# A change to a kernel

A Trainium2 kernel in raw Bass. Each change is traced through the code before it is run; then its result is given, and at the end why.

## The inputs

From the reference program:

~~~python
kernel_name = 'mk_early_fusion_embed_d1_tok_img1024_r4_98c23c'
~~~

The reference program's inputs, by name, type and shape:

~~~text
x: float32 [8, 3, 96, 96]
x_txt: int32 [8, 128]
mask_BS_i1_0: int32 [8, 128]
L0_tok_W: float32 [256, 768]
L0_tok_b: float32 [256]
L0_tok_cls_token: float32 [1, 1, 256]
L0_tok_pos_embedding: float32 [1, 37, 256]
L0_txt_token_W: float32 [30522, 256]
L0_txt_pos_W: float32 [128, 256]
L0_txt_type_W: float32 [2, 256]
L0_txt_ln_w: float32 [256]
L0_txt_ln_b: float32 [256]
L0_attn_Wq: float32 [256, 256]
L0_attn_bq: float32 [256]
L0_attn_Wk: float32 [256, 256]
L0_attn_bk: float32 [256]
L0_attn_Wv: float32 [256, 256]
L0_attn_bv: float32 [256]
L0_attn_Wo: float32 [256, 256]
L0_attn_bo: float32 [256]
L0_ffn_W1: float32 [4, 256, 1024]
L0_ffn_b1: float32 [4, 1024]
L0_ffn_W2: float32 [4, 1024, 256]
L0_ffn_b2: float32 [4, 256]
L0_ffn_Wg: float32 [256, 4]
L0_ffn_bg: float32 [4]
~~~

## The kernel

This version passes the check below. Parts that the changes do not touch are left out, as marked.

~~~python
import numpy as np
import concourse.bass as bass
from concourse import mybir
from contextlib import ExitStack
f32 = mybir.dt.float32
f16 = mybir.dt.float16
bf16 = mybir.dt.bfloat16
i32 = mybir.dt.int32
u32 = mybir.dt.uint32
ALU = mybir.AluOpType
ACT = mybir.ActivationFunctionType
AX = mybir.AxisListType
B, TXT, PATCHES = 8, 128, 36
IMG = PATCHES + 1
T = IMG + TXT
D, HEADS, HD = 256, 16, 16
ROT = HD // 2
PDIM = 768
FF, NE = 1024, 4
VOCAB = 30522
P = 128
K2 = D // P
KP = PDIM // P
KF = FF // P
GRP = 4
Q2 = T - P
QB = 64
QB0 = T - QB
IPB = 3
IT = -(-B // IPB)
TILES = B + IT
CAP = 14
assert CAP == (B * T + NE * (P - 1)) // P
NJ = CAP
NONE = 1 << 20
WS = 64.0
EPS = 1e-5
LNP = float(np.log(1024.0))
SC = 1.0 / np.sqrt(np.float32(HD))
TG = 4
CH = 3
HC2 = 8
PH = HEADS // K2
def img_rows(i):
    n = min(IPB, B - IPB * i)
    return n, n * IMG
class Steps:
    LEAD = 4
    def __init__(self, sem, names, by=1):
        self.sem, self.names, self.by = sem, list(names), by
        self.head = self.LEAD * len(self.names) * by
    def at(self, r, name=None):
        k = len(self.names) if name is None else self.names.index(name) + 1
        return r * (len(self.names) * self.by) + (k * self.by + self.head)
def program(nc, tok_tab, patches, w_patch, base_pos, base_add, pos_txt, ids, types, w_small, cols, rows_b,
            w_exp, c_f32, c_bits, out):
    ctx = ExitStack()
    with ctx:
        def sb(name, shape, dt):
            return ctx.enter_context(nc.sbuf_tensor(name, shape, dt))
        def sem(name):
            return ctx.enter_context(nc.semaphore(name))
        def steps(name, names, by=1):
            return Steps(sem(name), names.split(), by)
# ... lines 65 to 82 left out
        before = cb[:, CB["before"]:CB["before"] + P]
# ... lines 84 to 89 left out
        yo = [shared[:, (4 + i) * D:(5 + i) * D] for i in range(2)]
        res = shared[:, 6 * D:(6 + NJ) * D].rearrange("p (j n) -> p j n", j=NJ)
        wst = [shared[:, i * K2 * FF:(i + 1) * K2 * FF] for i in range(2)]
        kz = [shared[:, kz_at + i * HEADS * T // 2:kz_at + (i + 1) * HEADS * T // 2].bitcast(f16)
              .rearrange("p (h n) -> p h n", h=HEADS) for i in range(2)]
        wp = wst[0][:, 0:KP * D].rearrange("p (k n) -> p k n", k=KP)
        xp = wst[1][:, 0:KP * B * IMG].rearrange("p (k n) -> p k n", k=KP)
        wsm = shared[:, kz_at:kz_at + W_SMALL]
        wsh = sb("wsh", [P, W_SMALL], f16)
        wsl = sb("wsl", [P, W_SMALL], f16)
        def small(w, base, width):
            return w[:, base:base + K2 * width].rearrange("p (k n) -> p k n", k=K2)
        col = sb("col", [P, COLS], f32)
        bqk64 = sb("bqk64", [P, 4], f32)
        rb = sb("rb", [P, ROWS], f32)
        def row(name, n=1):
            return rb[:, RB[name]:RB[name] + n * D]
        WN = K2 * FF
        assert WN == KF * D and 2 * NE == B
        SEG = WN // P
        whl = sb("whl", [P, SEG, 2, 2 * NE * P], f16)
        ids_sb = sb("ids_sb", [P, B], i32)
        types_i = sb("types_i", [P, B], i32)
        types_f = sb("types_f", [P, B], f32)
        lnp = sb("lnp", [P, 1], f32)
        gelu_first = sb("gelu_first", [P, 1], f32)
        neghalf = sb("neghalf", [P, 4], f32)
        h_txt = sb("h_txt", [P, B, D], f32)
        h_img = sb("h_img", [P, IT, D], f32)
        base1 = sb("base1", [P, D], f32)
        base2 = sb("base2", [P, D], f32)
        x1 = sb("x1", [P, IT, D], f32)
        x1flat = x1[:, :, :].rearrange("p i n -> p (i n)")
        yn = x1flat[:, 0:K2 * T].rearrange("p (k n) -> p k n", k=K2)
        rden = x1flat[:, K2 * T:2 * K2 * T]
        xT = sb("xT", [P, 2, K2, B, T], f16)
        st_txt = sb("st_txt", [P, 2, B, 6], f32)
# ... lines 127 to 193 left out
        gh = [o[:, 0:FF].rearrange("p (k n) -> p k n", k=KF) for o in old]
        gl = [o[:, FF:2 * FF].rearrange("p (k n) -> p k n", k=KF) for o in old]
        xs = [o[:, 2 * FF:2 * FF + 2 * D].rearrange("p (a k n) -> p a k n", a=2, k=K2) for o in old]
        gf = junk[:, :, :].rearrange("p e n -> p (e n)").rearrange("p (k n) -> p k n", k=KF)
        bank = [ctx.enter_context(nc.psum_tensor(f"bank{i}", [P, 512], f32)) for i in range(8)]
        bQ, bK, bV, bM, bS, bY = bank[0], bank[1], bank[2], bank[3:5], bank[5:7], bank[7]
        scr = [nc.dram_tensor(f"scr{i}", (2, 2, P // GRP, GRP, T), f16, kind="Internal").ap() for i in range(2)]
        tokrows = nc.dram_tensor("tokrows", (B * T, 2 * D), f32, kind="Internal").ap()
# ... lines 202 to 249 left out
        wlo = steps("wlo", "l0 l1")
        total_ps, rank_ps, rows_ps = sem("total_ps"), sem("rank_ps"), sem("rows_ps")
        sort = Steps(sem("sort"), SORT_STEPS)
        sort.head = 0
        gat = [sem(f"gat{i}") for i in range(2)]
        idg, ids_out = steps("idg", "c"), steps("ids_out", "c")
        hbs = steps("hbs", "b")
        xtp = steps("xtp", "t")
        xsh = steps("xsh", "h")
        xsl = steps("xsl", "l")
        l1 = steps("l1", "a b")
        gel = steps("gel", " ".join(f"g{i}" for i in range(KF)))
        gsp_h = steps("gsp_h", "a b")
        gsp_l = steps("gsp_l", "a b")
        l2 = steps("l2", "o")
        yok = steps("yok", "l o")
        osc = [sem(f"osc{i}") for i in range(2)]
        chunks = [("d0", 0, HC2), ("d1", HC2, HC2)] + [(f"c{c}", CH * c, min(CH, HEADS - CH * c))
                                                       for c in range(-(-HEADS // CH))]
        head_at = [K2 * j + PH * k + u for k in range(K2) for u in range(2) for j in range(P // 32)]
        LANES_A = 8
        SCR = 64
        STK = 64
        block = ctx.enter_context(nc.Block())
        @block.sync
        def _(sp):
            for i in range(2):
                sp.sem_inc(stk_in[i], STK * Steps.LEAD)
            for i in range(3):
                sp.sem_inc(store[i], 16 * Steps.LEAD)
            sp.dma_start(ids_sb[:, :], ids).then_inc(ld_ids, 16)
# ... lines 281 to 296 left out
            def w_load(n, par):
                sp.dma_start(wst[par], w_exp[bass.ds(n, 1), :, :].rearrange("e p n -> (e p) n")).then_inc(ld_w[par], 16)
            sp.wait_ge(emb_ps, 1)
            w_load(0, 0)
            w_load(1, 1)
            def unstack(b, par, half):
                sp.wait_ge(rope.sem, rope.at(b, "lo"))
                sp.sem_inc(spare, 1)
                sp.wait_ge(rope_hi.sem, rope_hi.at(b))
                sp.wait_ge(stk_in[par], STK * Steps.LEAD + half * STK)
                sp.sem_inc(spare, 1)
                for w in range(2):
                    for a in range(2):
                        sp.dma_start(scr[par][w, a].rearrange("p g n -> g p n"), parts[par][:, a, w, :])\
                            .then_inc(scr_w[par], 16)
            def stack(b, par, half):
                sp.wait_ge(scr_w[par], half * SCR + SCR)
                sp.wait_ge(sps.sem, sps.at(b - 2))
                sp.sem_inc(spare, 1)
                for a in range(2):
                    sp.dma_start(stk[par][64 * a:64 * a + 64, 0, :, :].rearrange("p g n -> p (g n)"),
                                 scr[par][0, a].rearrange("p g n -> p (g n)").unsqueeze(0)
                                 .to_broadcast([2, 32, GRP * T])).then_inc(stk_in[par], 16)
                    sp.dma_start(stk[par][64 * a:64 * a + 64, 1, :, :].rearrange("p g n -> p (g n)"),
                                 scr[par][1].rearrange("c p g n -> (c p) (g n)")).then_inc(stk_in[par], 16)
            def keep(b, buf):
                sp.wait_ge(fin[0].sem, fin[0].at(b, "x"))
                sp.sem_inc(spare, 1)
                sp.dma_start(tokrows[bass.ds(b * T + IMG, TXT), :], rows[buf][:, :]).then_inc(store[buf], 16)
            def keep_img(i):
                n, m = img_rows(i)
                sp.wait_ge(fin[1].sem, fin[1].at(i, "x"))
                for j in range(n):
                    sp.dma_start(tokrows[(IPB * i + j) * T:(IPB * i + j) * T + IMG, :],
                                 rows[2][j * IMG:(j + 1) * IMG, :]).then_inc(store[2], 16)
            def weights(t, par):
                sp.wait_ge(wlo.sem, wlo.at(t))
                sp.sem_inc(spare, 1)
                w_load(t + 2, par)
# ... lines 336 to 361 left out
        def _(pool):
# ... lines 363 to 365 left out
            for b in range(B):
                pool.indirect_dma_start(h_txt[:, b, :], None, tok_tab,
                                        bass.IndirectOffsetOnAxis(ids_sb[:, b:b + 1], 0)).then_inc(te_in[b // TG], 16)
            pool.memset(neghalf[:, :], -0.5)
            for i in range(2):
# ... lines 371 to 386 left out
            def group(x, g):
                return x[:, TG * g:TG * g + TG]
            def inverse_std_txt(u, g):
                st = (txt_a, txt_b)[u]
                pool.wait_ge(st.sem, st.at(g, "v"))
                pool.tensor_tensor(group(rs_txt[:, u, :], g), group(ve_txt[:, u, :], g), neghalf[:, 0:TG], ALU.pow)\
                    .then_inc(txt_rs[u].sem, 1)
            def bias_txt(g):
                pool.wait_ge(ld_ln, 16)
                pool.wait_ge(txt_w.sem, txt_w.at(g))
                h = group(h_txt[:, :, :], g)
                pool.tensor_tensor(h, h, row("ln_b").unsqueeze(1).to_broadcast([P, TG, D]), ALU.add)\
                    .then_inc(txt_bias.sem, 1)
# ... lines 400 to 405 left out
            def w_small_low(c):
                pool.wait_ge(wsplit_a, 2)
                pool.tensor_tensor(wsl[:, c], wsm[:, c], wsh[:, c], ALU.subtract).then_inc(wsplit_p, 1)
            inverse_std_txt(1, 0)
            w_small_low(slice(0, K2 * 4 * P))
# ... lines 411 to 418 left out
            for i in range(IT):
                n, m = img_rows(i)
                pool.tensor_tensor(h_img[0:m, i, :], h_img[0:m, i, :], row("bo")[0:m, :], ALU.add).then_inc(img_rs, 1)
            def image_columns(b):
                pool.wait_ge(yt_hi.sem, yt_hi.at(b))
                pool.wait_ge(yt_lo.sem, yt_lo.at(b))
                pool.tensor_copy(yTi[:, :, bass.ds(b, 1), :].rearrange("p a b n -> p a (b n)"),
                                 yT[:, :, :, 0:IMG].rearrange("p a k n -> p (a k) n")).then_inc(yti.sem, 1)
            def inverse_std(r, u):
                pool.wait_ge(fin[u].sem, fin[u].at(r, "m"))
                pool.sem_inc(spare, 1)
                pool.tensor_scalar(gve[u][:, :], gmv[u][:, 1:2], EPS, None, ALU.add).then_inc(fin_rs[u].sem, 1)
                pool.wait_ge(fin_rs[u].sem, fin_rs[u].at(r, "e"))
                pool.tensor_tensor(grs[u][:, :], gve[u][:, :], neghalf[:, 0:1], ALU.pow).then_inc(fin_rs[u].sem, 1)
            def w_low(n, par, k):
                c = k * WN // 2
                pool.wait_ge(w64.sem, w64.at(n, f"h{k}"))
                hi, lo = (whl[:, k * SEG // 2:(k + 1) * SEG // 2, a, bass.ds(n * P, P)] for a in range(2))
                pool.tensor_tensor(lo, wst[par][:, c:c + WN // 2].rearrange("p (s m) -> p s m", m=P), hi, ALU.subtract)\
                    .then_inc(wlo.sem, 1)
            def batch(t, par, prev=True, img=None):
                w_low(t, par, 0)
                w_low(t, par, 1)
                if img is not None:
                    inverse_std(img, 1)
                if prev:
                    image_columns(t - 1)
                    inverse_std(t - 1, 0)
            batch(0, 0, prev=False)
            with pool.Fori(0, 2) as i:
                batch(2 * i + 1, 1)
                batch(2 * i + 2, 0)
            batch(5, 1)
            batch(6, 0, img=0)
            batch(7, 1, img=1)
# ... lines 454 to 460 left out
            def gather(j, par):
                pool.tensor_copy(from_ids[par][:, :], from_rows[:, bass.ds(j, 1)]).then_inc(idg.sem, 1)
                pool.wait_ge(idg.sem, idg.at(j - 2))
                pool.sem_inc(spare, 1)
                pool.indirect_dma_start(xg[par][:, :], None, tokrows,
                                        bass.IndirectOffsetOnAxis(from_ids[par][:, :], 0)).then_inc(gat[par], 16)
            def scatter_out(j, par):
                pool.tensor_copy(to_ids[par][:, :], to_rows[:, bass.ds(j, 1)]).then_inc(ids_out.sem, 1)
                pool.wait_ge(ids_out.sem, ids_out.at(j))
                pool.wait_ge(yok.sem, yok.at(j))
                pool.sem_inc(spare, 1)
                pool.indirect_dma_start(out, bass.IndirectOffsetOnAxis(to_ids[par][:, :], 0),
                                        yo[par], None,
                                        bounds_check=B * T - 1, oob_is_err=False).then_inc(osc[par], 16)
            def gather_next(j, par):
                pool.wait_ge(xtp.sem, xtp.at(j - 2))
                pool.wait_ge(hbs.sem, hbs.at(j - 2))
                gather(j, par)
            for j in range(2):
                pool.indirect_dma_start(xg[j][:, :], None, tokrows,
                                        bass.IndirectOffsetOnAxis(from_rows[:, j:j + 1], 0)).then_inc(gat[j], 16)
            pool.wait_ge(sort.sem, sort.at(0, "to_rows"))
            for j in (2, 3):
# ... lines 484 to 497 left out
        def _(act):
            for s in (rope_hi, v_ok, nm_hi, ex, yt_hi, w64, gel):
                act.sem_inc(s.sem, s.head)
            def normalise_txt(u, g):
                act.wait_ge(txt_off[u].sem, txt_off[u].at(g))
                for k in range(TG):
                    b = TG * g + k
                    act.activation(h_txt[:, b, :] if u == 0 else x1t[g][:, k, :], h_txt[:, b, :], ACT.Identity,
                                   bias=off_txt[:, u, b:b + 1], scale=rs_txt[:, u, b:b + 1]).then_inc(txt_n[u].sem, 1)
            def transposed_txt(g):
                for q in range(TG // 2 * g, TG // 2 * (g + 1)):
                    act.wait_ge(tt_ps, q + 1)
                    act.activation(xT[:, 0, :, 2 * q:2 * q + 2, IMG:T],
                                   bank[3 + q][:, :].rearrange("p (k b n) -> p k b n", k=K2, b=2), ACT.Copy)\
                       .then_inc(tt_hi, 1)
            normalise_txt(0, 0)
            act.wait_ge(ld_small, 48)
            act.activation(wsm, wsm, ACT.Copy, scale=WS).then_inc(wsplit_a, 1)
            normalise_txt(0, 1)
            act.wait_ge(wsplit_a, 1)
            act.activation(wsh[:, :], wsm, ACT.Copy).then_inc(wsplit_a, 1)
            act.activation(bqk64[:, :], col[:, 0:4], ACT.Copy, scale=WS).then_inc(wsplit_a, 1)
            normalise_txt(1, 0)
            for i in range(IT):
# ... lines 522 to 528 left out
            def rope_high(b, par, half):
                act.wait_ge(rope.sem, rope.at(b, "rot"))
                if not isinstance(half, int) or half > 0:
                    act.wait_ge(scr_w[par], half * SCR)
                act.activation(parts[par][:, 0, :, :], rot[:, :, :], ACT.Copy).then_inc(rope_hi.sem, 1)
            def v_rows(b, par):
                act.wait_ge(qkv.sem, qkv.at(b, "v"))
                act.wait_ge(yps.sem, yps.at(b - 2))
                act.activation(vv[par][:, :, 0:HD], bV[:, 0:D].rearrange("p (h n) -> p h n", h=HEADS), ACT.Copy,
                               scale=1 / WS).then_inc(v_ok.sem, 1)
                act.activation(vv2[par][0:Q2, :, 0:HD], bV[0:Q2, D:2 * D].rearrange("p (h n) -> p h n", h=HEADS), ACT.Copy,
                               scale=1 / WS).then_inc(v_ok.sem, 1)
            def exps(b, n):
                name, h0, hn = chunks[n]
                act.wait_ge(sps.sem, sps.at(b, name))
                act.wait_ge(yps.sem, yps.at(b - 1))
                m, w, to = (Q2, Q2, pr2) if name[0] == "d" else (P, T, pr)
                act.activation(to[0:m, h0:h0 + hn, :], bS[n % 2][0:m, 0:hn * w].rearrange("p (h n) -> p h n", h=hn),
                               ACT.Exp, bias=lnp[0:m, :], scale=SC).then_inc(ex.sem, 1)
            def turned(b):
                act.wait_ge(ynorm.sem, ynorm.at(b))
                act.wait_ge(wops[0].sem, wops[0].at(b - 1))
                act.wait_ge(yti.sem, yti.at(b - 1))
                for k in range(K2):
                    act.activation(yT[:, 0, k, :], yn[:, k, :], ACT.Identity, bias=col[:, 4 + k:5 + k])\
                       .then_inc(yt_hi.sem, 1)
            def maxima(b, par):
                act.wait_ge(mps.sem, mps.at(b, "t"))
                act.wait_ge(sps.sem, sps.at(b - 2))
                act.activation(nm[par][0:HEADS, :], bM[0][0:HEADS, 0:T], ACT.Copy, scale=-1.0).then_inc(nm_hi.sem, 1)
            def w_scale(n, par, half, k):
                c = slice(k * WN // 2, (k + 1) * WN // 2)
                act.wait_ge(ld_w[par], half * 16 + 16)
                act.activation(wst[par][:, c], wst[par][:, c], ACT.Copy, scale=WS).then_inc(w64.sem, 1)
            def w_high(n, par, k):
                c = k * WN // 2
                act.wait_ge(w64.sem, w64.at(n, f"s{k}"))
                act.activation(whl[:, k * SEG // 2:(k + 1) * SEG // 2, 0, bass.ds(n * P, P)],
                               wst[par][:, c:c + WN // 2].rearrange("p (s m) -> p s m", m=P), ACT.Copy)\
                   .then_inc(w64.sem, 1)
            def batch(t, par, half, prev=True, ahead=2):
                exps(t, 0)
                exps(t, 1)
                if prev:
                    turned(t - 1)
                exps(t, 2)
                if ahead >= 1:
                    w_scale(t + 1, 1 - par, half, 0)
                exps(t, 3)
                if ahead == 2:
                    rope_high(t + 2, par, half + (1 - par))
                exps(t, 4)
                exps(t, 5)
                if ahead >= 1:
                    w_high(t + 1, 1 - par, 0)
                exps(t, 6)
                exps(t, 7)
                if ahead >= 1:
                    maxima(t + 1, 1 - par)
                    w_scale(t + 1, 1 - par, half, 1)
                    w_high(t + 1, 1 - par, 1)
                if ahead == 2:
                    v_rows(t + 2, par)
# ... lines 592 to 610 left out
            def gelus(j):
                e = act.value_load(expert_of[0:1, bass.ds(j, 1)], min_val=0, max_val=NE - 1)
                for n in range(KF):
                    if n % 4 == 0:
                        half = "ab"[n // 4]
                        act.wait_ge(l1.sem, l1.at(j, half))
                        act.wait_ge(gsp_l.sem, gsp_l.at(j - 1, half))
                    act.activation(gf[:, n, :], bank[1 + n // 4][:, (n % 4) * P:(n % 4 + 1) * P], ACT.Gelu,
                                   bias=col[:, bass.ds(e * KF + (6 + n), 1)], scale=1 / WS).then_inc(gel.sem, 1)
            act.wait_ge(sort.sem, sort.at(0, "expert_of"))
            gelus(0)
# ... lines 622 to 626 left out
        def _(dve):
# ... lines 628 to 631 left out
            def group(x, g):
                return x[:, TG * g:TG * g + TG]
            def over_tiles(x):
                return x.unsqueeze(1).to_broadcast([P, TG, D])
# ... lines 636 to 649 left out
            def embed_txt(g):
                dve.wait_ge(te_in[g], 16 * TG)
                for k in range(TG):
                    b = TG * g + k
                    v.scalar_tensor_tensor(h_txt[:, b, :], typd[:, :], types_f[:, b:b + 1], h_txt[:, b, :],
                                           ALU.mult, ALU.add).then_inc(txt_a.sem, 1)
                dve.wait_ge(txt_a.sem, txt_a.at(g, f"e{TG - 1}"))
                h = group(h_txt[:, :, :], g)
                v.tensor_tensor(h, h, over_tiles(ptype[:, :]), ALU.add).then_inc(txt_a.sem, 1)
            def offset_txt(u, g):
                dve.wait_ge(txt_rs[u].sem, txt_rs[u].at(g))
                v.scalar_tensor_tensor(group(off_txt[:, u, :], g), group(mv_txt[:, u, :, 0], g), -1.0,
                                       group(rs_txt[:, u, :], g), ALU.mult, ALU.mult).then_inc(txt_off[u].sem, 1)
            def weigh_txt(g):
                dve.wait_ge(ld_ln, 16)
                dve.wait_ge(txt_n[0].sem, txt_n[0].at(g))
                h = group(h_txt[:, :, :], g)
                v.tensor_tensor(h, h, over_tiles(row("ln_w")), ALU.mult).then_inc(txt_w.sem, 1)
            def transposed_txt(g):
                for q in range(TG // 2 * g, TG // 2 * (g + 1)):
                    dve.wait_ge(tt_hi, q + 1)
                    x = xT[:, :, :, 2 * q:2 * q + 2, IMG:T]
                    v.tensor_tensor(x[:, 1], bank[3 + q][:, :].rearrange("p (k b n) -> p k b n", k=K2, b=2), x[:, 0],
                                    ALU.subtract).then_inc(tt_lo, 1)
            dve.wait_ge(ld_txt, 48)
            v.tensor_copy(types_f[:, :], types_i[:, :]).then_inc(prep, 1)
            v.tensor_tensor(typd[:, :], row("type1"), row("type0"), ALU.subtract).then_inc(prep, 1)
            v.tensor_tensor(ptype[:, :], ptype[:, :], row("type0"), ALU.add).then_inc(prep, 1)
            dve.wait_ge(prep, 3)
# ... lines 679 to 733 left out
            def rope_low(b, par, half):
                dve.wait_ge(rope_hi.sem, rope_hi.at(b))
                if not isinstance(half, int) or half > 0:
                    dve.wait_ge(scr_w[par], half * SCR)
                v.tensor_tensor(parts[par][:, 1, :, :], rot[:, :, :], parts[par][:, 0, :, :], ALU.subtract)\
                 .then_inc(rope.sem, 1)
            def spread(b, par, half):
                dve.wait_ge(stk_in[par], STK * (Steps.LEAD + 1) + half * STK)
                dve.wait_ge(sps.sem, sps.at(b - 2))
                kv = kz[par][:, :, :].rearrange("p (g h) n -> p g h n", g=GRP)
                for h in range(GRP):
                    v.tensor_scalar(kv[:, :, h, :], stk[par][:, 1, :, :], headmask[:, h:h + 1], None, ALU.mult)\
                     .then_inc(kz_ok.sem, 1)
# ... lines 747 to 760 left out
            def maxima_low(b, par):
                dve.wait_ge(nm_hi.sem, nm_hi.at(b))
                dve.wait_ge(sps.sem, sps.at(b - 2))
                v.scalar_tensor_tensor(nm[par][32:32 + HEADS, :], bM[0][0:HEADS, 0:T], -1.0, nm[par][0:HEADS, :],
                                       ALU.mult, ALU.subtract).then_inc(nm_lo.sem, 1)
            def normalise(b):
                dve.wait_ge(yps.sem, yps.at(b))
                v.reciprocal(rden, bK[:, 0:K2 * T]).then_inc(ynorm.sem, 1)
                dve.wait_ge(ynorm.sem, ynorm.at(b, "r"))
                v.tensor_tensor(yn.rearrange("p k n -> p (k n)"), bY[:, 0:K2 * T], rden, ALU.mult)\
                 .then_inc(ynorm.sem, 1)
            def turned(b):
                dve.wait_ge(yt_hi.sem, yt_hi.at(b))
                for k in range(K2):
                    v.scalar_tensor_tensor(yT[:, 1, k, :], yn[:, k, :], col[:, 4 + k:5 + k], yT[:, 0, k, :],
                                           ALU.add, ALU.subtract).then_inc(yt_lo.sem, 1)
            def residual_rows(r, u, buf, bk, kept, residual, m=P):
                dve.wait_ge(wops[u].sem, wops[u].at(r))
                dve.wait_ge(store[buf], kept)
                hr = rows[buf][0:m, D:2 * D]
                v.scalar_tensor_tensor(hr, bk[0:m, 0:D], 1 / WS, residual, ALU.mult, ALU.add).then_inc(fin[u].sem, 1)
            def statistics(r, u, buf, m=P):
                hr = rows[buf][0:m, D:2 * D]
                dve.wait_ge(fin[u].sem, fin[u].at(r, "h"))
                dve.sem_inc(spare, 1)
                v.bn_stats(g6[u][0:m, :], hr).then_inc(fin[u].sem, 1)
                dve.wait_ge(fin[u].sem, fin[u].at(r, "s"))
                dve.wait_ge(fin_rs[u].sem, fin_rs[u].at(r - 1))
                dve.sem_inc(spare, 1)
                v.bn_aggr(gmv[u][0:m, :], g6[u][0:m, :]).then_inc(fin[u].sem, 1)
# ... lines 791 to 806 left out
            def text_rows(b):
                return h_txt[:, bass.ds(b, 1), :].rearrange("p b n -> p (b n)")
            L = Steps.LEAD
            def batch(t, par, half, before, prev=True, ahead=2, img=None):
                if prev:
                    normalise(t - 1)
                if ahead == 2:
                    rotate(t + 2, 0)
                if img is not None:
                    m = img_rows(img)[1]
                    residual_rows(img, 1, 2, bQ, 16 * (L + IPB * img), h_img[0:m, img, :], m)
                    statistics(img, 1, 2, m)
                if prev:
                    turned(t - 1)
                if ahead >= 1:
                    spread(t + 1, 1 - par, before + 1)
                if ahead == 2:
                    rotate(t + 2, 1)
                if img is not None:
                    gate(img, 1, 2, B + img, img_rows(img)[1])
                if ahead >= 1:
                    maxima(t + 1, 0)
                if prev:
                    residual_rows(t - 1, 0, 1 - par, bQ, 16 * L + before * 16, text_rows(t - 1))
                    statistics(t - 1, 0, 1 - par)
                if ahead >= 1:
                    maxima(t + 1, 1)
                if ahead == 2:
                    rope_low(t + 2, par, half + 1)
                if ahead >= 1:
                    maxima(t + 1, 2)
                if ahead >= 1:
                    maxima(t + 1, 3)
                if prev:
                    gate(t - 1, 0, 1 - par, t - 1, parts=(0,))
                if ahead >= 1:
                    maxima_low(t + 1, 1 - par)
                if prev:
                    gate(t - 1, 0, 1 - par, t - 1, parts=(1,))
# ... lines 846 to 878 left out
            def link(ins, name):
                ins.then_inc(sort.sem, 1)
                dve.wait_ge(sort.sem, sort.at(0, name))
            def over_e(x):
                return x.unsqueeze(2).to_broadcast([P, TILES, NE])
            def over_r(x, n):
                return x.unsqueeze(1).to_broadcast([P, TILES, n])
# ... lines 886 to 913 left out
            v.tensor_tensor(id_in_tile[:, :, :], in_tile[:, :, :], rowid.unsqueeze(2).to_broadcast([P, TILES, NJ]),
                            ALU.mult).then_inc(sort.sem, 1)
            for r0, r1 in ((0, LANES_A), (LANES_A, TILES)):
                v.tensor_tensor(in_lane[:, r0:r1, :], lanes.unsqueeze(1).to_broadcast([P, r1 - r0, P]),
# ... lines 918 to 924 left out
            link(v.tensor_reduce(expert_f[:, 0:NJ], behind[:, :, :].rearrange("p e j -> p j e"), AX.X, ALU.add), "expert")
# ... lines 926 to 933 left out
            def expert_x(j, par):
                dve.wait_ge(xtp.sem, xtp.at(j))
                dve.wait_ge(l1.sem, l1.at(j - 2))
                xt = bank[0][:, 0:D].rearrange("p (k n) -> p k n", k=K2)
                v.tensor_copy(xs[par][:, 0, :, :], xt).then_inc(xsh.sem, 1)
                dve.wait_ge(xsh.sem, xsh.at(j))
                v.tensor_tensor(xs[par][:, 1, :, :], xt, xs[par][:, 0, :, :], ALU.subtract).then_inc(xsl.sem, 1)
            def start(j, par, half):
                e = dve.value_load(expert_of[0:1, bass.ds(j, 1)], min_val=0, max_val=NE - 1)
                dve.wait_ge(gat[par], 16 + 16 * half)
                hj = res[:, bass.ds(j, 1), :].rearrange("p j n -> p (j n)")
                v.tensor_tensor(hj, xg[par][:, D:2 * D], rb[:, bass.ds(e * D + RB["b2"], D)], ALU.add).then_inc(hbs.sem, 1)
            def split(j, par):
                for n, half in enumerate("ab"):
                    s = slice(4 * n, 4 * n + 4)
                    dve.wait_ge(gel.sem, gel.at(j, f"g{4 * n + 3}"))
                    dve.wait_ge(l2.sem, l2.at(j - 2))
                    v.tensor_copy(gh[par][:, s, :], gf[:, s, :]).then_inc(gsp_h.sem, 1)
                    dve.wait_ge(gsp_h.sem, gsp_h.at(j, half))
                    v.tensor_tensor(gl[par][:, s, :], gf[:, s, :], gh[par][:, s, :], ALU.subtract).then_inc(gsp_l.sem, 1)
            def result(j, par, half):
                dve.wait_ge(l2.sem, l2.at(j))
                dve.wait_ge(hbs.sem, hbs.at(j))
                if not isinstance(half, int) or half > 0:
                    dve.wait_ge(osc[par], half * 16)
                hj = res[:, bass.ds(j, 1), :].rearrange("p j n -> p (j n)")
                o = bank[5 + par][:, 0:2 * D].rearrange("p (s a m) -> p s a m", s=2, a=2)
                h2, y2 = (x.rearrange("p (s m) -> p s m", s=2) for x in (hj, yo[par]))
                v.scalar_tensor_tensor(h2, o[:, :, 1, :], 1 / WS, h2, ALU.mult, ALU.add).then_inc(yok.sem, 1)
                dve.wait_ge(yok.sem, yok.at(j, "l"))
                v.scalar_tensor_tensor(y2, o[:, :, 0, :], 1 / WS, h2, ALU.mult, ALU.add).then_inc(yok.sem, 1)
            expert_x(0, 0)
            start(0, 0, 0)
            expert_x(1, 1)
            start(1, 1, 0)
            split(0, 0)
            with dve.Fori(0, NJ // 2 - 1) as i:
                for par in (1, 0):
                    j = 2 * i + (2 - par)
                    expert_x(j + 1, 1 - par)
                    split(j, par)
                    start(j + 1, 1 - par, i + 1)
                    result(j - 1, 1 - par, i)
            split(NJ - 1, 1)
            result(NJ - 2, 0, NJ // 2 - 1)
            result(NJ - 1, 1, NJ // 2 - 1)
        @block.tensor
        def _(pe):
# ... lines 982 to 984 left out
            for k in range(KP):
                pe.wait_ge(ld_x[k // 2], 32)
                for i in range(IT):
                    n, m = img_rows(i)
                    last = mm(bank[i][0:m, 0:D], xp[:, k, IPB * i * IMG:IPB * i * IMG + m], wp[:, k, :],
                              start=k == 0, stop=k == KP - 1)
            last.then_inc(emb_ps, 1)
            pe.wait_ge(ld_c, 16)
            for i in range(IT):
                n, m = img_rows(i)
                pe.wait_ge(img, 3 * IT + 3 + i)
                for k in range(K2):
                    last = nc.tensor.transpose(bank[i][:, k * m:(k + 1) * m], x1[0:m, i, k * P:(k + 1) * P],
                                               ident[0:m, 0:m])
                last.then_inc(xt_ps, 1)
            def transpose_txt(g):
                for q in range(TG // 2):
                    for b in range(2):
                        at = 2 * q + b
                        pe.wait_ge(txt_n[1].sem, txt_n[1].at(g, f"n{at}"))
                        for k in range(K2):
                            last = nc.tensor.transpose(bank[3 + TG // 2 * g + q][:, (2 * k + b) * P:(2 * k + b + 1) * P],
                                                       x1t[g][:, at, k * P:(k + 1) * P], ident)
                    last.then_inc(tt_ps, 1)
            qkh, qkl = small(wsh, 0, 4 * P), small(wsl, 0, 4 * P)
            vwh, vwl = small(wsh, K2 * 4 * P, D), small(wsl, K2 * 4 * P, D)
            owh, owl = small(wsh, K2 * (4 * P + D), D), small(wsl, K2 * (4 * P + D), D)
            def project(b, a):
# ... lines 1013 to 1020 left out
                for eo in range(2):
                    m = 2 * a + eo
                    for k in range(K2):
                        for c, (w, x) in enumerate(((qkh, xh), (qkl, xh), (qkh, xl))):
                            last = mm(bk[:, eo * T:(eo + 1) * T], w[:, k, m * P:(m + 1) * P], x[k],
                                      start=k == 0 and c == 0, stop=k == K2 - 1 and c == 2)
                last.then_inc(qkv.sem, 1)
            def project_v(b):
                pe.wait_ge(v_ok.sem, v_ok.at(b - 1))
                for s in range(2):
                    o = bV[:, 0:D] if s == 0 else bV[0:Q2, D:2 * D]
                    for k in range(K2):
                        for c, (a, w) in enumerate(((0, vwh), (0, vwl), (1, vwh))):
                            x = xT[:, a, k, bass.ds(b, 1), (0 if s == 0 else P):(P if s == 0 else T)]\
                                .rearrange("p b n -> p (b n)")
                            last = mm(o, x, w[:, k, :], start=k == 0 and c == 0, stop=k == K2 - 1 and c == 2)
                last.then_inc(qkv.sem, 1)
            def maxima(b, par, g, pairs=(bM,)):
                pe.wait_ge(kz_ok.sem, kz_ok.at(b))
# ... lines 1040 to 1051 left out
                for u in range(2):
                    last = mm(bM[1][QB * u:QB * u + QB, 0:2 * T], stk[par][:, 0, g, QB0:T],
                              kz[par][:, GRP * g + 2 * u:GRP * g + 2 * u + 2, :], start=False, stop=True,
                              skip_group_check=True)
                last.then_inc(mps.sem, 1)
            def maxima_rows(b):
                pe.wait_ge(mx.sem, mx.at(b, "w1"))
                mm(bM[0][0:HEADS, 0:P], mx_a[:, :], ident, start=True, stop=True)
                mm(bM[0][0:HEADS, P:T], mx_w[:, :, :, :].rearrange("p g u e -> p (g u e)"), fold[:, QB - Q2:QB],
                   start=True, stop=True).then_inc(mps.sem, 1)
            def scores(b, par, n):
                name, h0, hn = chunks[n]
# ... lines 1064 to 1081 left out
            def products(b, par, n, ahead):
# ... lines 1083 to 1090 left out
                def pair(x, h):
                    return x[:, HD * (h % 2):HD * (h % 2) + 2 * HD]
                def padded(x, h):
                    at = 2 * HD * h - HD * (h % 2)
                    return x[:, :, :].rearrange("p h n -> p (h n)")[:, at:at + 2 * HD]
# ... lines 1096 to 1103 left out
                if n == len(chunks) - 1:
                    last.then_inc(yps.sem, 1)
            def output(bk, u, at, m=P):
                for k in range(K2):
                    for c, (a, w) in enumerate(((0, owh), (0, owl), (1, owh))):
                        last = mm(bk[0:m, 0:D], at(a, k), w[:, k, :], start=k == 0 and c == 0, stop=k == K2 - 1 and c == 2)
                last.then_inc(wops[u].sem, 1)
            def text_output(b, ahead, img=None):
                pe.wait_ge(yt_lo.sem, yt_lo.at(b))
                if ahead == 2:
                    pe.wait_ge(rope.sem, rope.at(b + 3, "qo"))
                if img is not None:
                    pe.wait_ge(fin[1].sem, fin[1].at(img, "h"))
                pe.wait_ge(fin[0].sem, fin[0].at(b - 1, "h"))
                output(bQ, 0, lambda a, k: yT[:, a, k, IMG:T])
            def image_output(i, bk):
                n, m = img_rows(i)
                pe.wait_ge(yti.sem, yti.at(IPB * i + n - 1))
                output(bk, 1, lambda a, k: yTi[:, K2 * a + k, IPB * i:IPB * i + n, :].rearrange("p b n -> p (b n)"), m)
            def batch(t, par, prev=True, ahead=2, img=None):
                scores(t, par, 0)
                scores(t, par, 1)
                if ahead == 2:
                    project(t + 2, 0)
                if img is not None:
                    pe.wait_ge(fin[0].sem, fin[0].at(t - 2, "h"))
                    image_output(img, bQ)
                scores(t, par, 2)
                if ahead == 2:
                    project(t + 2, 1)
                scores(t, par, 3)
                if prev:
                    text_output(t - 1, ahead, img)
                for g in range(GRP):
                    if ahead >= 1:
                        maxima(t + 1, 1 - par, g)
                    scores(t, par, 4 + g)
                    products(t, par, 2 + g, ahead)
                if ahead >= 1:
                    maxima_rows(t + 1)
                if ahead == 2:
                    project_v(t + 2)
                products(t, par, 6, ahead)
                products(t, par, 7, ahead)
# ... lines 1148 to 1176 left out
            for r in range(TILES):
                last = mm(bM[0][:, 0:NE], onesb, choice[:, r, :], start=r == 0, stop=r == TILES - 1)
            last.then_inc(total_ps, 1)
            ch = chosen[:, :, :].rearrange("p r e -> p (r e)")
            for back in range(TILES):
                at = (TILES - 1 - back) * NE
                last = mm(bM[1][:, 0:TILES * NE], onesb if back else before, ch[:, at:at + TILES * NE],
                          start=back == 0, stop=back == TILES - 1)
            last.then_inc(rank_ps, 1)
            pe.wait_ge(sort.sem, sort.at(0, "lanes_a"))
            for r in range(TILES):
                if r == LANES_A:
                    pe.wait_ge(sort.sem, sort.at(0, "lanes_b"))
                last = mm(bM[0][:, 0:NJ], in_lane[:, r, :], id_in_tile[:, r, :], start=r == 0, stop=r == TILES - 1)
            last.then_inc(rows_ps, 1)
            def expert_x(j, par, half):
                pe.wait_ge(gat[par], 16 + 16 * half)
                pe.wait_ge(xsl.sem, xsl.at(j - 1))
                for k in range(K2):
                    last = nc.tensor.transpose(bank[0][:, k * P:(k + 1) * P], xg[par][:, k * P:(k + 1) * P], ident)
                last.then_inc(xtp.sem, 1)
            def first(j, par, e):
                pe.wait_ge(xsl.sem, xsl.at(j))
                for n in range(KF):
                    if n % 4 == 0:
                        pe.wait_ge(gel.sem, gel.at(j - 1, f"g{n + 3}"))
                    for k in range(K2):
                        hi, lo = (whl[:, k * KF + n, a, 0:NE * P][:, bass.ds(e, P)] for a in range(2))
                        o = bank[1 + n // 4][:, (n % 4) * P:(n % 4 + 1) * P]
                        mm(o, hi, xs[par][:, 0, k, :], start=k == 0, stop=False)
                        mm(o, hi, xs[par][:, 1, k, :], start=False, stop=False)
                        last = mm(o, lo, xs[par][:, 0, k, :], start=False, stop=k == K2 - 1)
                    if n % 4 == 3:
                        last.then_inc(l1.sem, 1)
            def second(j, par, e):
                pe.wait_ge(yok.sem, yok.at(j - 2))
                o = bank[5 + par][:, 0:2 * D].rearrange("p (s a m) -> p s a m", s=K2, a=2)
                for n in range(KF):
                    if n % 4 == 0:
                        pe.wait_ge(gsp_l.sem, gsp_l.at(j, "ab"[n // 4]))
                    w = whl[:, K2 * n:K2 * n + K2, :, NE * P:2 * NE * P][:, :, :, bass.ds(e, P)]
                    mm(o, gh[par][:, n, :], w, start=n == 0, stop=False, skip_group_check=True)
                    last = mm(o[:, :, 0, :], gl[par][:, n, :], w[:, :, 0, :], start=False, stop=n == KF - 1,
                              skip_group_check=True)
                last.then_inc(l2.sem, 1)
            pe.wait_ge(sort.sem, sort.at(0, "packed"))
            pe.wait_ge(wlo.sem, wlo.at(B - 1))
            expert_x(0, 0, 0)
            expert_x(1, 1, 0)
            assert NE == 4 and NE ** (NJ // 2) <= 1 << 24
            words = [pe.value_load(packed[0:1, w:w + 1], min_val=0, max_val=NE ** (NJ // 2) - 1) for w in range(2)]
            def weights_of(j):
                return pe.snap(((words[j // (NJ // 2)] >> (2 * (j % (NJ // 2)))) & (NE - 1)) * P)
            e = weights_of(0)
            first(0, 0, e)
            for j in range(1, NJ):
                former, e = e, weights_of(j)
                if j + 1 < NJ:
                    expert_x(j + 1, (j + 1) % 2, (j + 1) // 2)
                first(j, j % 2, e)
                second(j - 1, (j - 1) % 2, former)
            second(NJ - 1, (NJ - 1) % 2, e)
SORT_STEPS = ("gmax is_max order pmax choice begun ntiles first1 first2 first3 places chosen "
              "place from_tile tile lane in_tile id_in_tile lanes_a lanes_b rows_g from_rows "
              "behind expert expert_of powers sum packed empty rows to_rows").split()
def layout(parts):
    at, n = {}, 0
    for name, width in parts:
        at[name] = n
        n += width
    return at, n
CF, CF_N = layout([("ident", P), ("cos", T), ("sin", T), ("fold", QB), ("headmask", GRP), ("rowid", TILES),
                   ("lanes", P), ("order", TILES * NE), ("jrow", NJ), ("powers", NJ // 2), ("tile_no", NJ), ("tile_rows", NJ)])
CB, CB_N = layout([("ident", P), ("mask_a", P), ("mask_b", T), ("mask_t", T), ("mask_t2", Q2), ("before", P),
                   ("ones", P), ("sel", HEADS)])
RB, ROWS = layout([("type0", D), ("type1", D), ("ln_w", D), ("ln_b", D), ("bo", D), ("wg", NE * D), ("b2", NE * D),
                   ("bg", NE)])
W_SMALL = K2 * (4 * P + 2 * D)
COLS = 4 + K2 + NE * KF
# ... lines 1256 to 1292 left out
def kernel(x, x_txt, mask_BS_i1_0, L0_tok_W, L0_tok_b, L0_tok_cls_token, L0_tok_pos_embedding, L0_txt_token_W,
# ... lines 1294 to 1299 left out
    def blocks(w):
        return np.ascontiguousarray(w.reshape(-1, P, w.shape[1]).transpose(1, 0, 2))
# ... lines 1302 to 1305 left out
    add = np.concatenate([a["L0_tok_cls_token"][0], np.tile(a["L0_tok_b"][None], (PATCHES, 1))])
    def even_odd(w):
        w = w.reshape(HEADS, ROT, 2, -1)
        return [w[:, :, j].reshape(P, -1) for j in range(2)]
# ... lines 1310 to 1317 left out
    arrays = {
        "tok_tab": a["L0_txt_token_W"], "patches": blocks(pt), "w_patch": blocks(a["L0_tok_W"].T),
        "base_pos": np.tile(pos, (IPB, 1)), "base_add": np.tile(add, (IPB, 1)), "pos_txt": a["L0_txt_pos_W"],
# ... lines 1321 to 1326 left out
    aps = {k: nc.dram_tensor(k, v.shape, mybir.dt.from_np(v.dtype), kind="ExternalInput").ap()
           for k, v in arrays.items()}
    out = nc.dram_tensor("out", (B * T, D), f32, kind="ExternalOutput").ap()
# ... lines 1330 to 1333 left out
~~~

## The check

Each version is built for the chip and then run in the instruction-level simulator with its race detector on. The run must end, and the outputs must be finite and agree with the reference within bounds. A version can fail by a data race, a semaphore race, a deadlock, NaN or inf, wrong values, a read of memory that it has not written, or a refusal by the build. The simulator fills memory that was never written with NaN and refuses most reads of bytes that still belong to an earlier tile.

## Change 1, to the kernel above

~~~diff
--- before.py
+++ after.py
@@ -107,7 +107,12 @@
         WN = K2 * FF
         assert WN == KF * D and 2 * NE == B
         SEG = WN // P
+        whl_at = nc.sbuf_base
         whl = sb("whl", [P, SEG, 2, 2 * NE * P], f16)
+        seg = [[nc.alloc_sbuf_tensor_at(f"seg{s}_{a}", [P, 2 * NE * P], f16, offset=whl_at + (2 * s + a) * 2 * NE * P * 2)
+                for a in range(2)] for s in range(SEG)]
+        later = [nc.alloc_sbuf_tensor_at(f"later{n}", [P, K2, 2, 2 * NE * P], f16,
+                                         offset=whl_at + 2 * K2 * n * 2 * NE * P * 2) for n in range(KF)]
         ids_sb = sb("ids_sb", [P, B], i32)
         types_i = sb("types_i", [P, B], i32)
         types_f = sb("types_f", [P, B], f32)
@@ -1201,7 +1206,7 @@
                     if n % 4 == 0:
                         pe.wait_ge(gel.sem, gel.at(j - 1, f"g{n + 3}"))
                     for k in range(K2):
-                        hi, lo = (whl[:, k * KF + n, a, 0:NE * P][:, bass.ds(e, P)] for a in range(2))
+                        hi, lo = (seg[k * KF + n][a][:, bass.ds(e, P)] for a in range(2))
                         o = bank[1 + n // 4][:, (n % 4) * P:(n % 4 + 1) * P]
                         mm(o, hi, xs[par][:, 0, k, :], start=k == 0, stop=False)
                         mm(o, hi, xs[par][:, 1, k, :], start=False, stop=False)
@@ -1209,12 +1214,13 @@
                     if n % 4 == 3:
                         last.then_inc(l1.sem, 1)
             def second(j, par, e):
+                e_second = pe.snap(e + NE * P)
                 pe.wait_ge(yok.sem, yok.at(j - 2))
                 o = bank[5 + par][:, 0:2 * D].rearrange("p (s a m) -> p s a m", s=K2, a=2)
                 for n in range(KF):
                     if n % 4 == 0:
                         pe.wait_ge(gsp_l.sem, gsp_l.at(j, "ab"[n // 4]))
-                    w = whl[:, K2 * n:K2 * n + K2, :, NE * P:2 * NE * P][:, :, :, bass.ds(e, P)]
+                    w = later[n][:, :, :, bass.ds(e_second, P)]
                     mm(o, gh[par][:, n, :], w, start=n == 0, stop=False, skip_group_check=True)
                     last = mm(o[:, :, 0, :], gl[par][:, n, :], w[:, :, 0, :], start=False, stop=n == KF - 1,
                               skip_group_check=True)
~~~

### Trace

1. The diff, hunk by hunk.
 - Allocation hunk: records `whl_at = nc.sbuf_base` just before `whl`, then adds 32 tensors `seg{s}_{a}` of [P, 1024] f16 and 8 tensors `later{n}` of [P, 2, 2, 1024] f16 at computed offsets.
 - `first`: `hi` and `lo` are read through `seg[k * KF + n][a]`, offset `e`.
 - `second`: a new `pe.snap(e + NE * P)`, and `w` is read through `later[n]` with `e_second`. No semaphore or PSUM bank changes.

2. Sizes. WN = 2 * 1024 = 2048, SEG = 16, 2 * NE * P = 1024 elements, which is 2048 bytes. `whl` takes 16 * 2 * 2048 = 65536 bytes per partition. Element (s, a, c) lies at 4096s + 2048a + 2c bytes.

3. Do the `seg` offsets match? The offset is (2s + a) * 2048. For s=0, a=0 it is 0; for s=7, a=1 it is 30720, and 4096 * 7 + 2048 is 30720; for s=15, a=1 it is 63488, ending at 65536. All three agree with the layout of `whl`.

4. Do the `later` offsets match? The expression 2 * K2 * n * 2 * NE * P * 2 is 8192n. The old slice began at segment 2n, hence 4096 * 2n = 8192n. For n=0 it is 0, for n=3 it is 24576, and for n=7 it is 57344, with 8192 bytes ending at 65536. Its inner strides are 2048, 1024 and 1 elements, the same as in `whl`.

5. Is the expert offset right? `weights_of` gives (word & 3) * 128, so `e` is 0, 128, 256 or 384. In `first`, `bass.ds(e, P)` ends at 512 at most, inside 1024. In `second`, `e_second` is 512 to 896, ending at 1024 at most. The old form added 512 by its static slice `NE * P:2 * NE * P`. The start column is the same for each expert. At j=1, `second(0, 0, former)` receives the expert of tile 0; at j=7 it receives that of tile 6; the last call uses `e` of tile 13. The snap derives from that argument, so the newly chosen expert is not mixed in.

6. Does the snap yield a stale register? It is evaluated at each call and its result is a local value. The sum depends on `e`, already snapped, and no store to that register is printed. Up to two weight offsets plus one second-layer offset are needed at once. The number of registers is not printed, and the Trainium skill does not say; this remains a small build risk.

7. Are the operands legal? `w` is [P, 2, 2, 128], 512 moving columns, into `o` of 2 * 2 * 128 = 512 fp32, one 2 KiB bank. `w[:, :, 0, :]` has 256 columns, matching `o[:, :, 0, :]`. The stationary `hi` is [P, 128]. Partitions come from dim 0 alone, as the Trainium skill's SBUF page requires. Every added offset is a multiple of 2048 bytes, so it preserves the element alignment of `whl_at`.

8. Who writes the bytes under the new names? ScalarE writes part 0 in `w_high` through `whl[..., 0, bass.ds(n * P, P)]`, and GpSimd writes part 1 in `w_low`. Matrices n = 0 to 7 fill columns 0 to 1023. `w_low` waits `w64.at(n, f"h{k}")`, then increments `wlo`. The PE queue has `pe.wait_ge(wlo.sem, wlo.at(B - 1))` before `first(0, 0, e)`. With two steps per matrix and head 8, that waits for 7 * 2 + 2 + 8 = 24, the full count. The wait precedes all alias reads and covers both writers through the chain, whichever tensor name is used.

9. Is `whl_at` really the start of `whl`? The capture is directly before `sb("whl", ...)`, with no allocation between. The preceding `rb` holds 5 * 256 + 2 * 1024 + 4 = 3332 floats, 13328 bytes, not a multiple of 32 (remainder 16). If the allocator rounded the start only when allocating, the aliases could sit a few bytes low and read shifted weights. If it keeps the base rounded, they coincide. The printed lines do not show the rounding, so a wrong-value risk stays open.

10. Does space grow? The aliases are placed by explicit offset within the 64 KiB of `whl`; their placement asks for no new range. Whether the allocator objects to overlap is not shown.

11. Weighing: offsets, strides, expert columns and waits all agree with the former reads. The riskiest access is the first `seg` read; its bytes are ordered by the `wlo` wait of 24, with its address resting on `whl_at`. The forecast is a pass, with shifted weights from base rounding as the leading alternative and a build refusal next.

Verdict before the run: it passes the check (chance of passing: 82 in 100).

### Result

The version was refused by the build.

~~~text
AssertionError: SBUF tensor seg0_0_49 offset=74096 not aligned to 32
  line 1336, in kernel: program(nc, **aps, out=out)
  line 112, in program: seg = [[nc.alloc_sbuf_tensor_at(f"seg{s}_{a}", [P, 2 * NE * P], f16, offset=whl_at + (2 * s + a) * 2 * NE * P * 2)
~~~

## Why change 1 failed

Another version passed the same check. Against the failing version (the hunks that bear on the fault; 5 others are left out):

~~~diff
--- before.py
+++ after.py
@@ -106,13 +106,8 @@
             return rb[:, RB[name]:RB[name] + n * D]
         WN = K2 * FF
         assert WN == KF * D and 2 * NE == B
-        SEG = WN // P
-        whl_at = nc.sbuf_base
-        whl = sb("whl", [P, SEG, 2, 2 * NE * P], f16)
-        seg = [[nc.alloc_sbuf_tensor_at(f"seg{s}_{a}", [P, 2 * NE * P], f16, offset=whl_at + (2 * s + a) * 2 * NE * P * 2)
-                for a in range(2)] for s in range(SEG)]
-        later = [nc.alloc_sbuf_tensor_at(f"later{n}", [P, K2, 2, 2 * NE * P], f16,
-                                         offset=whl_at + 2 * K2 * n * 2 * NE * P * 2) for n in range(KF)]
+        HN = WN // 2
+        wh, wl = ([sb(f"{n}{k}", [P, 2 * NE * HN], f16) for k in range(2)] for n in ("wh", "wl"))
         ids_sb = sb("ids_sb", [P, B], i32)
         types_i = sb("types_i", [P, B], i32)
         types_f = sb("types_f", [P, B], f32)
@@ -1205,25 +1192,25 @@
                 for n in range(KF):
                     if n % 4 == 0:
                         pe.wait_ge(gel.sem, gel.at(j - 1, f"g{n + 3}"))
+                    at = e * HN + n * P
+                    o = bank[1 + n // 4][:, (n % 4) * P:(n % 4 + 1) * P]
                     for k in range(K2):
-                        hi, lo = (seg[k * KF + n][a][:, bass.ds(e, P)] for a in range(2))
-                        o = bank[1 + n // 4][:, (n % 4) * P:(n % 4 + 1) * P]
-                        mm(o, hi, xs[par][:, 0, k, :], start=k == 0, stop=False)
-                        mm(o, hi, xs[par][:, 1, k, :], start=False, stop=False)
-                        last = mm(o, lo, xs[par][:, 0, k, :], start=False, stop=k == K2 - 1)
+                        mm(o, wh[k][:, bass.ds(at, P)], xs[par][:, 0, k, :], start=k == 0, stop=False)
+                        mm(o, wh[k][:, bass.ds(at, P)], xs[par][:, 1, k, :], start=False, stop=False)
+                        last = mm(o, wl[k][:, bass.ds(at, P)], xs[par][:, 0, k, :], start=False, stop=k == K2 - 1)
                     if n % 4 == 3:
                         last.then_inc(l1.sem, 1)
             def second(j, par, e):
-                e_second = pe.snap(e + NE * P)
                 pe.wait_ge(yok.sem, yok.at(j - 2))
-                o = bank[5 + par][:, 0:2 * D].rearrange("p (s a m) -> p s a m", s=K2, a=2)
+                o = bank[5 + par][:, 0:D]
                 for n in range(KF):
                     if n % 4 == 0:
                         pe.wait_ge(gsp_l.sem, gsp_l.at(j, "ab"[n // 4]))
-                    w = later[n][:, :, :, bass.ds(e_second, P)]
-                    mm(o, gh[par][:, n, :], w, start=n == 0, stop=False, skip_group_check=True)
-                    last = mm(o[:, :, 0, :], gl[par][:, n, :], w[:, :, 0, :], start=False, stop=n == KF - 1,
-                              skip_group_check=True)
+                    k, c = divmod(n, KF // 2)
+                    at = e * HN + (NE * HN + c * D)
+                    mm(o, gh[par][:, n, :], wh[k][:, bass.ds(at, D)], start=n == 0, stop=False)
+                    mm(o, gl[par][:, n, :], wh[k][:, bass.ds(at, D)], start=False, stop=False)
+                    last = mm(o, gh[par][:, n, :], wl[k][:, bass.ds(at, D)], start=False, stop=n == KF - 1)
                 last.then_inc(l2.sem, 1)
             pe.wait_ge(sort.sem, sort.at(0, "packed"))
             pe.wait_ge(wlo.sem, wlo.at(B - 1))
~~~

The first alias fails. `whl_at = nc.sbuf_base` is read before `whl` is allocated. For s=0, a=0 the offset `whl_at + (2 * s + a) * 2 * NE * P * 2` adds nothing, so the message's 74096 is `whl_at` itself. 74096 = 32 * 2315 + 16, and the builder asserts that an explicit offset be a multiple of 32. That rule comes from the message. The Trainium skill's operand rule asks only for element alignment, which 74096 meets for f16, so the builder is stricter here.

The arithmetic fits `rb`, the allocation just before: 3332 floats are 13328 bytes, and 74096 - 13328 = 60768 = 32 * 1899. `rb` likely starts on a multiple of 32 and leaves the raw end as the base, while `sb` rounds the next start upward. `whl` would then begin at 74112, 16 bytes above `whl_at`. That start is not printed.

Every further `seg` or `later` offset adds a multiple of 2048, so all share the remainder 16.

The first printed hunk of the repair removes `whl_at`, `seg` and `later` and allocates `wh` and `wl` through `sb`. The second printed hunk reads those real tensors. No hand-computed address remains, so the cause is cured and the assertion is not merely avoided.

On a chip. The build refuses this version, so no program exists and nothing reaches a chip.

The trace in hindsight. Step 7 stopped short: "Every added offset is a multiple of 2048 bytes, so it preserves the element alignment of `whl_at`." The sentence is true, but adding such offsets preserves a remainder of 16 modulo 32 just as well, and only element alignment was considered, not a builder rule on explicit offsets.

Step 9 came close. It found 13328 bytes for `rb` with remainder 16 and asked whether `nc.sbuf_base` equals the start of `whl`. It then considered only shifted weights, left the point open, and step 11 ranked it below a pass. `sb` likely rounds the start of a tensor itself, whereas `alloc_sbuf_tensor_at` takes the caller's number as it stands; the remainder of 16 after `rb` was the warning.

Step 11's "all agree with the former reads" holds only relative to a base never established. Its forecast of a pass was false, and so was its choice of the first `seg` read as the riskiest point: the build stops at the allocation of `seg0_0`, before any read of it. The other counts stand: 65536 bytes for `whl`, 4096s + 2048a, 8192n, and the `wlo` wait of 24. The register and overlap risks of steps 6 and 10 were not what the message reports.

To carry over. When a change places aliases with `alloc_sbuf_tensor_at` from `nc.sbuf_base` read before an allocation, check the base modulo 32 from the size of the preceding tensor, because that value can be an unrounded end and not the start of the next tensor.
